# A change to a kernel

A Trainium2 kernel in Tile. Each change is traced through the code before it is run; then its result is given, and at the end why.

## The reference

~~~python
import numpy as np
import jax
import jax.numpy as jnp
def _softmax(x, axis=-1):
    return jax.nn.softmax(x, axis=axis)
def _gelu(x):
    return jax.nn.gelu(x, approximate=True)
def _silu(x):
    return jax.nn.silu(x)
def _sigmoid(x):
    return jax.nn.sigmoid(x)
def _layernorm(x, axis=-1, eps=1e-05):
    m = jnp.mean(x, axis=axis, keepdims=True)
    v = jnp.var(x, axis=axis, keepdims=True)
    return (x - m) / jnp.sqrt(v + eps)
def _scatter_add(tgt, idx, src, axis=0):
    return tgt.at[idx].add(src)
def _segment_sum(src, seg, n):
    return jax.ops.segment_sum(src, seg, n)
kernel_name = 'mk_adaln_d1_jaxref_r4_bd6188'
def setup_inputs(seed: int=0):
    np.random.seed(seed)
    _w = jnp.asarray
    def _L0_attn_setup():
        import jax, jax.numpy as jnp
        import numpy as np
        D_MODEL = 256
        N_HEADS = 16
        SEQ_LEN = 512
        BATCH = 4
        D_HEAD = D_MODEL // N_HEADS
        key = jax.random.key(seed)
        ks = jax.random.split(key, 5)
        s = 1.0 / np.sqrt(D_MODEL)
        x = jax.random.normal(ks[0], (BATCH, SEQ_LEN, D_MODEL), dtype=jnp.float32)
        W_qkv = jax.random.uniform(ks[1], (3 * D_MODEL, D_MODEL), jnp.float32, -s, s)
        b_qkv = jax.random.uniform(ks[2], (3 * D_MODEL,), jnp.float32, -s, s)
        W_o = jax.random.uniform(ks[3], (D_MODEL, D_MODEL), jnp.float32, -s, s)
        b_o = jax.random.uniform(ks[4], (D_MODEL,), jnp.float32, -s, s)
        return {'x': x, 'W_qkv': W_qkv, 'b_qkv': b_qkv, 'W_o': W_o, 'b_o': b_o}
    _L0_attn_in = _L0_attn_setup()
    def _L0_ffn_setup():
        import jax, jax.numpy as jnp
        import numpy as np
        D_MODEL, D_FF, N_EXPERTS, TOP_K = (256, 512, 8, 2)
        B, S = (2, 512)
        key = jax.random.key(seed)
        k1, k2, k3, k4 = jax.random.split(key, 4)
        scale = 0.02
        return {'x': jax.random.normal(k1, (B, S, D_MODEL), dtype=jnp.float32), 'gate_w': jax.random.normal(k2, (D_MODEL, N_EXPERTS), dtype=jnp.float32) * scale, 'w1': jax.random.normal(k3, (N_EXPERTS, D_MODEL, D_FF), dtype=jnp.float32) * scale, 'w2': jax.random.normal(k4, (N_EXPERTS, D_FF, D_MODEL), dtype=jnp.float32) * scale}
    _L0_ffn_in = _L0_ffn_setup()
    _L0_c = _w((lambda *s: np.random.randn(*s).astype(np.float32) * 0.05)(4, 256))
    _L0_wmod = _w((lambda *s: np.random.randn(*s).astype(np.float32) * 0.05)(256, 6 * 256) * 256 ** (-0.5))
    _d = {'L0_attn_x': _L0_attn_in['x'], 'L0_attn_W_qkv': _L0_attn_in['W_qkv'], 'L0_attn_b_qkv': _L0_attn_in['b_qkv'], 'L0_attn_W_o': _L0_attn_in['W_o'], 'L0_attn_b_o': _L0_attn_in['b_o'], 'L0_ffn_gate_w': _L0_ffn_in['gate_w'], 'L0_ffn_w1': _L0_ffn_in['w1'], 'L0_ffn_w2': _L0_ffn_in['w2'], 'L0_c': _L0_c, 'L0_wmod': _L0_wmod}
    _x0 = _d['L0_attn_x']
    _d['L0_attn_x'] = jax.random.normal(jax.random.fold_in(jax.random.key(seed), 1), (4, 1024, 256), dtype=_x0.dtype)
    del _x0
    return _d
def reference(L0_attn_x, L0_attn_W_qkv, L0_attn_b_qkv, L0_attn_W_o, L0_attn_b_o, L0_ffn_gate_w, L0_ffn_w1, L0_ffn_w2, L0_c, L0_wmod):
    def _L0_attn_ref(x, W_qkv, b_qkv, W_o, b_o):
        import jax, jax.numpy as jnp
        import numpy as np
        D_MODEL = 256
        N_HEADS = 16
        SEQ_LEN = 512
        BATCH = 4
        D_HEAD = D_MODEL // N_HEADS
        b, t, d = x.shape
        qkv = x @ W_qkv.T + b_qkv
        qkv = qkv.reshape(b, t, 3, N_HEADS, D_HEAD)
        Q, K, V = jnp.moveaxis(qkv, 2, 0)
        Q = Q.transpose(0, 2, 1, 3)
        K = K.transpose(0, 2, 1, 3)
        V = V.transpose(0, 2, 1, 3)
        scores = jnp.einsum('bhqd,bhkd->bhqk', Q, K) / np.sqrt(D_HEAD)
        causal = jnp.triu(jnp.full((t, t), -jnp.inf, dtype=scores.dtype), k=1)
        attn = jax.nn.softmax(scores + causal, axis=-1)
        O = jnp.einsum('bhqk,bhkd->bhqd', attn, V)
        O = O.transpose(0, 2, 1, 3).reshape(b, t, d)
        return O @ W_o.T + b_o
    def _L0_ffn_ref(x, gate_w, w1, w2):
        import jax, jax.numpy as jnp
        import numpy as np
        D_MODEL, D_FF, N_EXPERTS, TOP_K = (256, 512, 8, 2)
        B, S = (2, 512)
        router_logits = jnp.einsum('bsd,de->bse', x, gate_w)
        top_logits, top_idx = jax.lax.top_k(router_logits, TOP_K)
        top_w = jax.nn.softmax(top_logits, axis=-1)
        combine = jnp.sum(jax.nn.one_hot(top_idx, N_EXPERTS, dtype=x.dtype) * top_w[..., None], axis=-2)
        h = jax.nn.silu(jnp.einsum('bsd,edf->ebsf', x, w1))
        y = jnp.einsum('ebsf,efd->ebsd', h, w2)
        out = jnp.einsum('ebsd,bse->bsd', y, combine)
        return out
    x = L0_attn_x
    mod = (_silu(L0_c) @ L0_wmod).reshape(L0_c.shape[0], 6, 1, -1)
    sa, ca, ga, sb, cb, gb = (mod[:, 0], mod[:, 1], mod[:, 2], mod[:, 3], mod[:, 4], mod[:, 5])
    ga = (2 * (ga >= 0) - 1) * jnp.maximum(jnp.abs(ga), 0.25)
    gb = (2 * (gb >= 0) - 1) * jnp.maximum(jnp.abs(gb), 0.25)
    h = _layernorm(x, axis=-1) * (1 + ca) + sa
    x = x + ga * _L0_attn_ref(h, L0_attn_W_qkv, L0_attn_b_qkv, L0_attn_W_o, L0_attn_b_o)
    h = _layernorm(x, axis=-1) * (1 + cb) + sb
    x = x + gb * _L0_ffn_ref(h, L0_ffn_gate_w, L0_ffn_w1, L0_ffn_w2)
    return x
_drawn_inputs = setup_inputs
def setup_inputs(seed=0):
    import zlib
    import numpy as np
    out = dict(_drawn_inputs(seed))
    spreads = {}
    factors = {'L0_attn_W_qkv': 7.467,
     'L0_attn_b_qkv': 8.0,
     'L0_attn_W_o': 5.903,
     'L0_attn_b_o': 21.513,
     'L0_ffn_gate_w': 4.912,
     'L0_ffn_w1': 4.274,
     'L0_ffn_w2': 4.233,
     'L0_c': 3.062,
     'L0_wmod': 3.011}
    for name, (base, spread) in spreads.items():
        noise = np.random.default_rng([zlib.crc32(name.encode()), seed]).standard_normal(out[name].shape)
        drawn = base * np.exp(spread * noise) if base else spread * noise
        out[name] = jnp.asarray(drawn.astype(out[name].dtype))
    for name, factor in factors.items():
        out[name] = (out[name] * factor).astype(out[name].dtype)
    return out
~~~

## The kernel

This version passes the check below. Parts that the changes do not touch are left out, as marked.

~~~python
from collections import deque
from contextlib import ExitStack
import concourse.bass as bass
import concourse.tile as tile
from concourse import mybir
from concourse.masks import make_identity
from concourse._compat import with_exitstack
F32 = mybir.dt.float32
I32 = mybir.dt.int32
AF = mybir.ActivationFunctionType
ALU = mybir.AluOpType
AX = mybir.AxisListType
PSUM = bass.MemoryType.PSUM
DRAM = bass.MemoryType.DRAM
P = 128
D = 256
NDC = D // P
H = 16
DH = D // H
HW = 32
NQD = H * HW // P
E = 8
FF = 512
NFC = FF // P
BLK = 256
FW = 8
RW = D + 2
EPS = 1e-5
MASKED = -3.0e38
SCALE = 1.0 / DH**0.5
def layer_norm_stats(nc, pool, x_b, eps, tag):
    nt = x_b.shape[1]
    mv = pool.tile([P, nt, 2], F32, tag=f"mv{tag}", name=f"mv{tag}")
    for t in range(nt):
        st = pool.tile([P, 6], F32, tag=f"st{tag}", name=f"st{tag}")
        nc.vector.bn_stats(st, x_b[:, t, :])
        nc.vector.bn_aggr(mv[:, t, :], st)
    ve = pool.tile([P, nt], F32, tag=f"ve{tag}", name=f"ve{tag}")
    nc.vector.tensor_scalar(ve, mv[:, :, 1], EPS, None, ALU.add)
    rs = pool.tile([P, nt], F32, tag=f"rs{tag}", name=f"rs{tag}")
    nc.scalar.activation(rs, mv[:, :, 1], AF.Sqrt, bias=eps)
    nc.vector.reciprocal(rs, rs)
    nw = pool.tile([P, nt], F32, tag=f"nw{tag}", name=f"nw{tag}")
# ... lines 44 to 48 left out
def normalized(nc, pool, x_b, mv, rs, half, tag):
    xn = pool.tile([P, 4, D], F32, tag=f"xn{tag}", name=f"xn{tag}")
    for i in range(4):
        t = 4 * half + i
        nc.vector.tensor_scalar(
            xn[:, i, :], x_b[:, t, :], mv[:, t, 0:1], rs[:, t : t + 1], ALU.subtract, ALU.mult
        )
    return xn
def transposed(nc, ps, xn, dc, ident, out, scale, bias):
    for i in range(4):
        nc.tensor.transpose(ps[:, i * P : (i + 1) * P], xn[:, i, dc * P : (dc + 1) * P], ident)
    nc.scalar.activation(out, ps, AF.Identity, bias=bias, scale=scale)
# ... lines 61 to 78 left out
):
    nc = tc.nc
    B, T, _ = x.shape
    NT = T // P
    NH = T // 512
    NTOK = B * T
    NB = (2 * NTOK - E) // BLK + E
    JUNK = E * NTOK
    const = ctx.enter_context(tc.tile_pool(name="const", bufs=1))
    xpool = ctx.enter_context(tc.tile_pool(name="xpool", bufs=1))
    dram = ctx.enter_context(tc.tile_pool(name="dram", bufs=1, space=DRAM))
    slots = dram.tile([JUNK + BLK, RW], F32, name="slots")
    results = dram.tile([2 * NTOK, D], F32, name="results")
    def ctile(shape, name, dtype=F32):
        return const.tile(shape, dtype, tag=name, name=name)
    xs = [xpool.tile([P, NT, D], F32, tag=f"x{b}", name=f"x{b}") for b in range(B)]
    x_view = x.rearrange("b (t p) d -> b p t d", p=P)
    out_view = out.rearrange("b (t p) d -> b p t d", p=P)
    for h in range(2):
        nc.sync.dma_start(out=xs[0][:, 4 * h : 4 * h + 4, :], in_=x_view[0, :, 4 * h : 4 * h + 4, :])
    ident = ctile([P, P], "ident")
    make_identity(nc, ident)
    sel = ctile([P, 4, HW], "sel")
    nc.gpsimd.memset(sel, 0.0)
    nc.gpsimd.affine_select(
        out=sel, in_=sel, compare_op=ALU.not_equal, fill=1.0, base=-DH,
        pattern=[[-HW, 4], [0, HW]], channel_multiplier=1,
    )
    cmask, kmask = ctile([P, P], "cmask"), ctile([P, P], "kmask")
    for mask, sign in ((cmask, 1), (kmask, -1)):
        nc.gpsimd.memset(mask, 0.0)
        nc.gpsimd.affine_select(
            out=mask, in_=mask, compare_op=ALU.is_ge, fill=MASKED, base=0,
            pattern=[[-sign, P]], channel_multiplier=sign,
        )
    lower, upto = ctile([P, E, E], "lower"), ctile([P, E, E], "upto")
    for mask, op in ((lower, ALU.is_gt), (upto, ALU.is_ge)):
        nc.gpsimd.memset(mask, 1.0)
        nc.gpsimd.affine_select(
            out=mask, in_=mask, compare_op=op, fill=0.0, base=0,
            pattern=[[1, E], [-1, E]], channel_multiplier=0,
        )
    before, ones = ctile([P, P], "before"), ctile([P, P], "ones")
# ... lines 122 to 125 left out
        pattern=[[1, P]], channel_multiplier=-1,
    )
    def counted(pattern, name, base=0, channel=0):
        shape = [P, *(n for _, n in pattern)]
        i = ctile(shape, name + "_i", I32)
        nc.gpsimd.iota(i, pattern=pattern, base=base, channel_multiplier=channel)
        f = ctile(shape, name)
        nc.gpsimd.tensor_copy(f, i)
        return i, f
# ... lines 135 to 139 left out
    cumt = ctile([P, NT + 1, E], "cumt")
    nc.gpsimd.memset(cumt, 0.0)
    eps = ctile([P, 1], "eps")
    nc.gpsimd.memset(eps, EPS)
    negmax = [ctile([P, 4, P], f"negmax{i}") for i in range(NH)]
    for t in negmax:
        nc.gpsimd.memset(t, 0.0)
    gates = ctile([P, B, 2, D], "gates")
    mods2 = ctile([P, B, 2, D], "mods2")
    top_w = ctile([P, B, 2, NT], "top_w")
    modT = ctile([P, 12, B], "modT")
    scale1 = ctile([P, 2, B], "scale1")
    gw = ctile([P, NDC, E], "gw")
    with tc.tile_pool(name="setup", bufs=1) as sp, tc.tile_pool(name="setup2", bufs=2) as sp2, tc.tile_pool(
        name="setup_ps", bufs=2, space=PSUM
    ) as sps:
        sc = sp.tile([P, NDC, B], F32, name="sc")
        nc.scalar.dma_start(out=sc, in_=cT.rearrange("(c p) b -> p c b", p=P))
        wm = sp.tile([P, NDC, 6 * D], F32, name="wm")
        nc.scalar.dma_start(out=wm, in_=wmod.rearrange("(c p) n -> p c n", p=P))
        nc.scalar.activation(sc, sc, AF.Silu)
        ps_m = sps.tile([P, 12, B], F32, name="ps_m")
        for n in range(12):
            for dc in range(NDC):
                nc.tensor.matmul(
                    ps_m[:, n, :], wm[:, dc, n * P : (n + 1) * P], sc[:, dc, :],
# ... lines 166 to 169 left out
        scb = sp.tile([P, NDC, B, P], F32, name="scb")
        nc.vector.tensor_copy(scb, sc.unsqueeze(3).to_broadcast([P, NDC, B, P]))
        for b in range(B):
            ps_g = sps.tile([P, 2, D], F32, name="ps_g")
# ... lines 174 to 179 left out
            g = sp2.tile([P, 2, D], F32, name="g")
            nc.scalar.copy(g, ps_g)
            sg = sp2.tile([P, 2, D], F32, name="sg")
# ... lines 183 to 186 left out
            ps_g = sps.tile([P, 2, D], F32, name="ps_g")
# ... lines 188 to 195 left out
    blank = dram.tile([P * FW, RW], F32, name="blank")
    with tc.tile_pool(name="fill", bufs=1) as fp:
        fill = fp.tile([P, FW, RW], F32, name="fill")
# ... lines 199 to 203 left out
    FILLS = list(range(0, JUNK + BLK, P * FW))
    def fill_slots(r):
        n = min(P * FW, JUNK + BLK - r)
        nc.sync.dma_start(
            out=slots[r : r + n, :].rearrange("(p j) d -> p j d", j=FW),
            in_=blank[0:n, :].rearrange("(p j) d -> p j d", j=FW),
        )
    with ExitStack() as actx:
        def pool(name, bufs, **kw):
            return actx.enter_context(tc.tile_pool(name=name, bufs=bufs, **kw))
        onp = pool("onp", 6)
        nrm = pool("nrm", 2)
        wgp = pool("wgp", 1)
        apool = pool("apool", 1)
        small = pool("small", 3)
        xnp = pool("xnp", 1)
        htp = pool("htp", 2)
        qkp = pool("qkp", 3)
        pp = pool("pp", 4)
        mdp = pool("mdp", 3)
        ps_sc = pool("ps_sc", 3, space=PSUM)
        ps_av = pool("ps_av", 1, space=PSUM)
        ps_mi = pool("ps_mi", 1, space=PSUM)
        def load(ap_in, shape, name, eng=nc.sync):
            t = apool.tile(shape, F32, tag=name, name=name)
            eng.dma_start(out=t, in_=ap_in)
            return t
        wq_s = load(wq.rearrange("(c p) n -> p c n", p=P), [P, NDC, NQD * P], "wq_s")
        wk_s = load(wk.rearrange("(c p) n -> p c n", p=P), [P, NDC, NQD * P], "wk_s")
        wv_s = load(wv.rearrange("(c p) n -> p c n", p=P), [P, NDC, D], "wv_s")
        bq_s = load(bq, [P, NQD], "bq_s", nc.scalar)
        bk_s = load(bk, [P, NQD], "bk_s", nc.scalar)
        bv_s = load(bv.partition_broadcast(P), [P, D], "bv_s", nc.scalar)
        for b in range(1, B):
            nc.sync.dma_start(out=xs[b], in_=x_view[b])
        wo_s = load(wo.rearrange("(q p) n -> p q n", p=P), [P, NQD, D], "wo_s")
        nc.sync.dma_start(out=gw, in_=gate_w.rearrange("(c p) e -> p c e", p=P))
        vaug = [apool.tile([P, NT, H, HW], F32, tag=f"vaug{i}", name=f"vaug{i}") for i in range(2)]
        for v in vaug:
            nc.gpsimd.memset(v[:, :, :, DH:HW], 1.0)
        st = {}
        def misc(early=False):
            if early:
                return ps_sc.tile([P, 2, 512], F32, tag="sc", name="ps_e")[:, 0, :]
            return ps_mi.tile([P, 512], F32, tag="mi", name="ps_mi")
        def ln_pieces(b, early=False):
            def begin():
                st["ln", b] = layer_norm_stats(nc, small, xs[b], eps, "a")
                st["hT", b] = htp.tile([P, NDC, T], F32, tag="hT", name="hT")
            def piece(half, dc):
                def run():
                    if dc == 0:
                        st["xn", b] = normalized(nc, xnp, xs[b], *st["ln", b], half, "a")
                    transposed(
                        nc, misc(early), st["xn", b], dc, ident,
                        st["hT", b][:, dc, half * 512 : (half + 1) * 512],
                        scale1[:, dc, b : b + 1], modT[:, dc, b : b + 1],
                    )
                return run
            return [begin] + [piece(h, dc) for h in range(NH) for dc in range(NDC)]
        def v_pieces(b, early=False):
            def piece(t):
                def run():
                    ps = misc(early)
                    for dc in range(NDC):
                        nc.tensor.matmul(
                            ps[:, 0:D], st["hT", b][:, dc, t * P : (t + 1) * P], wv_s[:, dc, :],
                            start=(dc == 0), stop=(dc == NDC - 1),
                        )
                    nc.vector.tensor_tensor(
                        vaug[b % 2][:, t, :, 0:DH],
                        ps[:, 0:D].rearrange("p (h d) -> p h d", d=DH),
                        bv_s.rearrange("p (h d) -> p h d", d=DH),
                        ALU.add,
                    )
                return run
            return [piece(t) for t in range(NT)]
        def qk_pieces(u, early=False):
            b, qd = divmod(u, NQD)
            def piece(which, half):
                def run():
                    if (which, u) not in st:
                        st[which, u] = qkp.tile([P, T], F32, tag=which, name=which)
                    w = wq_s if which == "qT" else wk_s
                    cols = slice(half * 512, (half + 1) * 512)
                    ps = misc(early)
                    for dc in range(NDC):
                        nc.tensor.matmul(
                            ps, w[:, dc, qd * P : (qd + 1) * P], st["hT", b][:, dc, cols],
                            start=(dc == 0), stop=(dc == NDC - 1),
                        )
                    if which == "qT":
                        nc.vector.tensor_scalar(
                            st[which, u][:, cols], ps, bq_s[:, qd : qd + 1], SCALE, ALU.add, ALU.mult
                        )
                    else:
                        nc.scalar.activation(
                            st[which, u][:, cols], ps, AF.Identity, bias=bk_s[:, qd : qd + 1], scale=1.0
                        )
                return run
            return [piece(w, half) for half in range(NH) for w in ("qT", "kT")]
        m_steps = [(qt, kb) for qt in range(NT) for kb in range(qt // 4 + 1)]
        def m_step(u, i):
            qt, kb = m_steps[i]
            last = kb == qt // 4
            n = (qt % 4 + 1) * P if last else 512
            qT, kT = st["qT", u], st["kT", u]
            for pr in range(2):
                if kb == 0:
                    md = mdp.tile([P, 2, P + 2], F32, tag=f"md{pr}", name=f"md{pr}")
                    st["md", pr] = md, 0
                md, have = st["md", pr]
                ps = ps_sc.tile([P, 2, 512], F32, tag="sc", name="ps_max")
                for jj in range(2):
                    r = HW * (2 * pr + jj)
                    nc.tensor.matmul(
                        ps[:, jj, 0:n], qT[r : r + DH, qt * P : (qt + 1) * P],
                        kT[r : r + DH, kb * 512 : kb * 512 + n], start=True, stop=True,
                    )
                free = n - P if last else n
                if free:
                    nc.vector.tensor_reduce(md[:, :, P + have], ps[:, :, 0:free], AX.X, ALU.max)
                    have += 1
                    st["md", pr] = md, have
                if last:
                    nc.vector.tensor_tensor(
                        md[:, :, 0:P], ps[:, :, free:n], cmask.unsqueeze(1).to_broadcast([P, 2, P]), ALU.add
                    )
                    r = HW * 2 * pr + DH
                    nc.vector.tensor_reduce(
                        negmax[qt // 4][:, qt % 4, r : r + HW + 1 : HW], md[:, :, 0 : P + have],
                        AX.X, ALU.max, negate=True,
                    )
        def max_rows(u, half, early=False):
            def run():
                ps = misc(early)
                for i in range(4):
                    nc.tensor.transpose(ps[:, i * P : (i + 1) * P], negmax[half][:, i, :], ident)
                q = st["qT", u][:, half * 512 : (half + 1) * 512]
                nc.vector.tensor_tensor(q, q, ps, ALU.add)
            return run
        s_steps = [(qb, kt) for qb in range(NH) for kt in range(4 * qb + 4)]
        def s_step(u, i):
            qb, kt = s_steps[i]
            r0 = max(0, kt - 4 * qb) * P
            n = 512 - r0
            qT, kT = st["qT", u], st["kT", u]
            pts = []
            for pr in range(2):
                ps = ps_sc.tile([P, 2, 512], F32, tag="sc", name="ps_s")
                for jj in range(2):
                    r = HW * (2 * pr + jj)
                    nc.tensor.matmul(
                        ps[:, jj, 0:n], kT[r : r + DH + 1, kt * P : (kt + 1) * P],
                        qT[r : r + DH + 1, qb * 512 + r0 : (qb + 1) * 512], start=True, stop=True,
                    )
                if kt >= 4 * qb:
                    nc.vector.tensor_tensor(
                        ps[:, :, 0:P], ps[:, :, 0:P], kmask.unsqueeze(1).to_broadcast([P, 2, P]), ALU.add
                    )
                pt = pp.tile([P, 2, 512], F32, tag="pt", name="pt")
                nc.scalar.activation(pt[:, :, 0:n], ps[:, :, 0:n], AF.Exp)
                pts.append(pt)
            return u, qb, kt, r0, pts
        def av_step(u, qb, kt, r0, pts):
            b, qd = divmod(u, NQD)
            if kt == 0:
                st["av"] = ps_av.tile([P, 512], F32, tag="av", name="av")
            av = st["av"]
            for j in range(4):
                nc.tensor.matmul(
                    av[HW * j : HW * (j + 1), r0:512], vaug[b % 2][:, kt, 4 * qd + j, :],
                    pts[j // 2][:, j % 2, 0 : 512 - r0], start=(kt == 0), stop=(kt == 4 * qb + 3),
                )
            if kt < 4 * qb + 3:
                return None
            ot = nrm.tile([P, 512], F32, tag="ot", name="ot")
            nc.vector.tensor_copy(ot, av)
            def run():
                if ("on", u) not in st:
                    st["on", u] = onp.tile([P, T], F32, tag="on", name="on")
                ps = misc()
                nc.tensor.matmul(ps, sel.rearrange("p j i -> p (j i)"), ot, start=True, stop=True)
                rec = nrm.tile([P, 512], F32, tag="rec", name="rec")
                nc.vector.reciprocal(rec, ps)
                nc.vector.tensor_tensor(st["on", u][:, qb * 512 : (qb + 1) * 512], ot, rec, ALU.mult)
            return run
        def gated_wo(b):
            def run():
                st["wg", b] = wgp.tile([P, NQD, D], F32, tag="wg", name="wg")
                nc.gpsimd.tensor_tensor(
                    st["wg", b], wo_s, gates[:, b, 0:1, :].to_broadcast([P, NQD, D]), ALU.mult
                )
            return run
        def wo_pieces(b):
            def piece(t):
                def run():
                    ps = misc()
                    for qd in range(NQD):
                        nc.tensor.matmul(
                            ps[:, 0:D], st["on", NQD * b + qd][:, t * P : (t + 1) * P], st["wg", b][:, qd, :],
                            start=(qd == 0), stop=(qd == NQD - 1),
                        )
                    nc.vector.tensor_tensor(xs[b][:, t, :], xs[b][:, t, :], ps[:, 0:D], ALU.add)
                return run
            return [piece(t) for t in range(NT)]
        for f in ln_pieces(0, True) + qk_pieces(0, True) + v_pieces(0, True) + qk_pieces(1, True):
            f()
        for i in range(len(m_steps)):
            m_step(0, i)
        max_rows(0, 0, True)()
        NU = B * NQD
        todo = deque([max_rows(0, 1)])
        pending = None
        def finish(av):
            run = av_step(*av)
            if run is not None:
                todo.appendleft(run)
        for u in range(NU):
            b, qd = divmod(u, NQD)
            if qd == 0 and b + 1 < B:
                todo.extend(ln_pieces(b + 1))
            if qd < 2 and b > 0:
                todo.extend(wo_pieces(b - 1)[4 * qd : 4 * qd + 4])
            if qd == 1 and b + 1 < B:
                todo.extend(v_pieces(b + 1))
            if qd == 2:
                todo.append(gated_wo(b))
            if u + 2 < NU:
                todo.extend(qk_pieces(u + 2))
            if u > 1:
                for r in FILLS[3 * (u - 2) : 3 * (u - 1)]:
                    fill_slots(r)
            for i in range(len(s_steps)):
                now = s_step(u, i)
                if u + 1 < NU:
                    m_step(u + 1, i)
                    if m_steps[i][0] == 4 and m_steps[i][1] == 0:
                        todo.appendleft(max_rows(u + 1, 0))
                if pending is not None:
                    finish(pending)
                pending = now
                for _ in range(-(-len(todo) // (len(s_steps) - i))):
                    todo.popleft()()
            if u + 1 < NU:
                todo.appendleft(max_rows(u + 1, 1))
        finish(pending)
        todo.extend(wo_pieces(B - 1))
        while todo:
            todo.popleft()()
    with ExitStack() as ectx:
        def pool(name, bufs, **kw):
            return ectx.enter_context(tc.tile_pool(name=name, bufs=bufs, **kw))
# ... lines 457 to 468 left out
        NJ = BLK // P
        st = {}
        def misc():
            return ps_x.tile([P, 512], F32, tag="x", name="ps_r")
        def route_pieces(b):
            def begin():
                st["ln2"] = layer_norm_stats(nc, rp, xs[b], eps, "b")
                st["hr"] = hrp.tile([P, NT, RW], F32, tag="hr", name="hr")
                st["lg"] = rp.tile([P, NT, E], F32, tag="lg", name="lg")
            def rows(half):
                def run():
                    mv, rs = st["ln2"]
                    for i in range(4):
                        t = 4 * half + i
                        row = st["hr"][:, t, 0:D]
                        nc.vector.scalar_tensor_tensor(
                            row, xs[b][:, t, :], mv[:, t, 0:1], mods2[:, b, 0, :], ALU.subtract, ALU.mult
                        )
                        nc.vector.scalar_tensor_tensor(
                            row, row, rs[:, t : t + 1], mods2[:, b, 1, :], ALU.mult, ALU.add
                        )
                return run
            def turned(half, dc):
                def run():
                    if dc == 0:
                        st["h2T"] = h2p.tile([P, NDC, 512], F32, tag="h2T", name="h2T")
                    ps = misc()
                    for i in range(4):
                        nc.tensor.transpose(
                            ps[:, i * P : (i + 1) * P], st["hr"][:, 4 * half + i, dc * P : (dc + 1) * P], ident
                        )
                    nc.scalar.copy(st["h2T"][:, dc, :], ps)
                return run
            def logits(half):
                def run():
                    ps = misc()
                    for i in range(4):
                        for dc in range(NDC):
                            nc.tensor.matmul(
                                ps[:, i * E : (i + 1) * E], st["h2T"][:, dc, i * P : (i + 1) * P], gw[:, dc, :],
                                start=(dc == 0), stop=(dc == NDC - 1),
                            )
                    nc.vector.tensor_copy(
                        st["lg"][:, 4 * half : 4 * half + 4, :],
                        ps[:, 0 : 4 * E].rearrange("p (i e) -> p i e", e=E),
                    )
# ... lines 515 to 519 left out
        def tmp(name, shape, dtype=F32):
            return rp.tile(shape, dtype, tag=name, name=name)
# ... lines 522 to 571 left out
        def send(b, k):
            hr = st["hr"]
            nc.vector.tensor_copy(hr[:, :, D].bitcast(I32), goes[k][:, b * NT : (b + 1) * NT])
            nc.vector.tensor_copy(hr[:, :, D + 1], top_w[:, b, k, :])
            for t in range(NT):
                sent = nc.gpsimd.indirect_dma_start(
                    out=slots, out_offset=bass.IndirectOffsetOnAxis(ap=st["slot"][:, k, t : t + 1], axis=0),
                    in_=hr[:, t, :], in_offset=None,
                ).ins
                tc.declare_no_dep(sent, group="sent", reason="no two tokens have the same slot")
                tc.add_to_no_dep_group("sent", sent)
# ... lines 583 to 585 left out
        ps = misc()[:, 0:E]
# ... lines 587 to 619 left out
        def fetch(i):
# ... lines 621 to 627 left out
            xb = xbp.tile([P, NJ, RW], F32, tag="xb", name="xb")
            nc.sync.dma_start(out=xb, in_=slots[bass.ds(r, BLK), :].rearrange("(p j) d -> p j d", j=NJ))
            wa = wp.tile([P, NDC, FF], F32, tag="wa", name="wa")
            nc.sync.dma_start(out=wa, in_=w1[bass.ds(e, 1)].rearrange("a (c p) f -> p (a c) f", p=P))
            wb = wp.tile([P, NFC, D], F32, tag="wb", name="wb")
            nc.sync.dma_start(out=wb, in_=w2[bass.ds(e, 1)].rearrange("a (c p) d -> p (a c) d", p=P))
            return xb, wa, wb
        def turned(xb):
            ps = ps_x.tile([P, NDC, BLK], F32, tag="x", name="ps_x")
            for dc in range(NDC):
                for j in range(NJ):
                    nc.tensor.transpose(ps[:, dc, j * P : (j + 1) * P], xb[:, j, dc * P : (dc + 1) * P], ident)
            xt = xtp.tile([P, NDC, BLK], F32, tag="xt", name="xt")
            nc.vector.tensor_copy(xt, ps)
            return xt
        def hidden(xt, w):
            hs = hp.tile([P, NFC, BLK], F32, tag="hs", name="hs")
            for f2 in range(NFC // 2):
                ps = ps_h.tile([P, 2, BLK], F32, tag="h", name="ps_h")
# ... lines 647 to 655 left out
        def answered(xb, hs, w):
            ps = ps_y.tile([P, NJ, D], F32, tag="y", name="ps_y")
# ... lines 658 to 663 left out
            y = yp.tile([P, NJ, D], F32, tag="y", name="y")
# ... lines 665 to 672 left out
        ready, last = None, None
# ... lines 674 to 684 left out
        def results_of(n):
            b, half = divmod(n, 2)
            y = op.tile([P, 2, 4, D], F32, tag="yy", name="yy")
            for k in range(2):
                r = k * NTOK + b * T + half * 512
                (nc.sync, nc.scalar)[k].dma_start(
                    out=y[:, k], in_=results[r : r + 512, :].rearrange("(t p) d -> p t d", p=P)
                )
            return y
# ... lines 694 to 707 left out
def kernel(**inputs):
# ... lines 709 to 712 left out
    def by_head(m):
        padded = np.zeros((H, HW, m.shape[1]), m.dtype)
        padded[:, :DH] = m.reshape(H, DH, -1)
        return padded
    w_qkv, b_qkv = a["attn_W_qkv"], a["attn_b_qkv"][:, None]
    bk = by_head(b_qkv[D : 2 * D])
    bk[:, DH] = 1.0
    wo = by_head(np.ascontiguousarray(a["attn_W_o"].T))
    wo[0, DH] = a["attn_b_o"]
# ... lines 722 to 738 left out
    for name, v in laid.items():
        v = np.ascontiguousarray(v)
        arrays[f"in_{name}_dram"] = v
        args.append(
            nc.dram_tensor(f"in_{name}_dram", v.shape, mybir.dt.from_np(v.dtype), kind="ExternalInput").ap()
        )
    args.append(nc.dram_tensor("out_0_dram", laid["x"].shape, F32, kind="ExternalOutput").ap())
# ... lines 746 to 750 left out
~~~

## The check

Each version is built for the chip and then run in the instruction-level simulator with its race detector on. The run must end, and the outputs must be finite and agree with the reference within bounds. A version can fail by a data race, a semaphore race, a deadlock, NaN or inf, wrong values, a read of memory that it has not written, or a refusal by the build. The simulator fills memory that was never written with NaN and refuses most reads of bytes that still belong to an earlier tile. Tile gives a tile its slot at its first write; tiles of one tag take their slots in the order in which the code first writes them, while other ready work may be reordered; a deadlock over slots is found when the kernel is built. The race detector takes semaphore waits and drains, with what follows from them, as order. Queue order serves between TensorE's matmuls and transposes, except in the row-tile case below; on another engine it does not order a compute instruction's write after an earlier compute instruction's read, whatever the distance. It also counts as data races, when nothing orders them, two engines on one PSUM bank and 32-partition quadrant, reads included; two matmuls from different row tiles of one tiling mode into one bank and quadrant; and two Pool instructions in which different Q7 cores both read or both write the same 16 partitions, the cores being counted from each operand's start partition. A wait on an engine's compute instruction covers its earlier compute instructions. Most reads of SBUF or PSUM bytes last written under another tensor's name are refused, padding included.

## Change 1, to the kernel above

~~~diff
--- before.py
+++ after.py
@@ -98,19 +98,19 @@
         nc.sync.dma_start(out=xs[0][:, 4 * h : 4 * h + 4, :], in_=x_view[0, :, 4 * h : 4 * h + 4, :])
     ident = ctile([P, P], "ident")
     make_identity(nc, ident)
-    sel = ctile([P, 4, HW], "sel")
-    nc.gpsimd.memset(sel, 0.0)
+    extra = ctile([P, 1], "extra")
+    nc.gpsimd.memset(extra, 0.0)
+    for j in range(4):
+        nc.gpsimd.affine_select(
+            out=extra, in_=extra, compare_op=ALU.not_equal, fill=-1.0, base=-HW * j - DH,
+            pattern=[[0, 1]], channel_multiplier=1,
+        )
+    cmask = ctile([P, 512], "cmask")
+    nc.gpsimd.memset(cmask, 0.0)
     nc.gpsimd.affine_select(
-        out=sel, in_=sel, compare_op=ALU.not_equal, fill=1.0, base=-DH,
-        pattern=[[-HW, 4], [0, HW]], channel_multiplier=1,
+        out=cmask[:, 512 - P : 512], in_=cmask[:, 512 - P : 512], compare_op=ALU.is_ge, fill=MASKED,
+        base=0, pattern=[[-1, P]], channel_multiplier=1,
     )
-    cmask, kmask = ctile([P, P], "cmask"), ctile([P, P], "kmask")
-    for mask, sign in ((cmask, 1), (kmask, -1)):
-        nc.gpsimd.memset(mask, 0.0)
-        nc.gpsimd.affine_select(
-            out=mask, in_=mask, compare_op=ALU.is_ge, fill=MASKED, base=0,
-            pattern=[[-sign, P]], channel_multiplier=sign,
-        )
     lower, upto = ctile([P, E, E], "lower"), ctile([P, E, E], "upto")
     for mask, op in ((lower, ALU.is_gt), (upto, ALU.is_ge)):
         nc.gpsimd.memset(mask, 1.0)
@@ -141,15 +141,13 @@
     nc.gpsimd.memset(cumt, 0.0)
     eps = ctile([P, 1], "eps")
     nc.gpsimd.memset(eps, EPS)
-    negmax = [ctile([P, 4, P], f"negmax{i}") for i in range(NH)]
-    for t in negmax:
-        nc.gpsimd.memset(t, 0.0)
     gates = ctile([P, B, 2, D], "gates")
     mods2 = ctile([P, B, 2, D], "mods2")
     top_w = ctile([P, B, 2, NT], "top_w")
     modT = ctile([P, 12, B], "modT")
     scale1 = ctile([P, 2, B], "scale1")
     gw = ctile([P, NDC, E], "gw")
+    wq_s, wk_s = ctile([P, NDC, D], "wq_s"), ctile([P, NDC, D], "wk_s")
     with tc.tile_pool(name="setup", bufs=1) as sp, tc.tile_pool(name="setup2", bufs=2) as sp2, tc.tile_pool(
         name="setup_ps", bufs=2, space=PSUM
     ) as sps:
@@ -157,6 +155,10 @@
         nc.scalar.dma_start(out=sc, in_=cT.rearrange("(c p) b -> p c b", p=P))
         wm = sp.tile([P, NDC, 6 * D], F32, name="wm")
         nc.scalar.dma_start(out=wm, in_=wmod.rearrange("(c p) n -> p c n", p=P))
+        for w, w_s in ((wq, wq_s), (wk, wk_s)):
+            padded = sp2.tile([P, NDC, H, HW], F32, name="padded")
+            nc.sync.dma_start(out=padded, in_=w.rearrange("(c p) (h w) -> p c h w", p=P, w=HW))
+            nc.gpsimd.tensor_copy(w_s.rearrange("p c (h d) -> p c h d", d=DH), padded[:, :, :, 0:DH])
         nc.scalar.activation(sc, sc, AF.Silu)
         ps_m = sps.tile([P, 12, B], F32, name="ps_m")
         for n in range(12):
@@ -211,36 +213,55 @@
     with ExitStack() as actx:
         def pool(name, bufs, **kw):
             return actx.enter_context(tc.tile_pool(name=name, bufs=bufs, **kw))
-        onp = pool("onp", 6)
+        apool = pool("apool", 1)
+        ocp = pool("ocp", 2)
         nrm = pool("nrm", 2)
         wgp = pool("wgp", 1)
-        apool = pool("apool", 1)
         small = pool("small", 3)
         xnp = pool("xnp", 1)
-        htp = pool("htp", 2)
-        qkp = pool("qkp", 3)
-        pp = pool("pp", 4)
-        mdp = pool("mdp", 3)
+        htp = pool("htp", 1)
+        qkc = pool("qkc", 2)
+        pp = pool("pp", 6)
+        mxp = pool("mxp", 3)
+        dnp = actx.enter_context(tc.tile_pool(name="dnp", bufs=3, space=DRAM))
         ps_sc = pool("ps_sc", 3, space=PSUM)
         ps_av = pool("ps_av", 1, space=PSUM)
         ps_mi = pool("ps_mi", 1, space=PSUM)
+        def atile(shape, name):
+            return apool.tile(shape, F32, tag=name, name=name)
         def load(ap_in, shape, name, eng=nc.sync):
-            t = apool.tile(shape, F32, tag=name, name=name)
+            t = atile(shape, name)
             eng.dma_start(out=t, in_=ap_in)
             return t
-        wq_s = load(wq.rearrange("(c p) n -> p c n", p=P), [P, NDC, NQD * P], "wq_s")
-        wk_s = load(wk.rearrange("(c p) n -> p c n", p=P), [P, NDC, NQD * P], "wk_s")
+        bq_s, bk_s = atile([P, 2], "bq_s"), atile([P, 2], "bk_s")
+        for src, dst in ((bq, bq_s), (bk, bk_s)):
+            for a in range(2):
+                for j in range(4):
+                    r = 64 * a + DH * j
+                    nc.scalar.dma_start(out=dst[r : r + DH, :], in_=src[HW * j : HW * j + DH, a : NQD : 2])
         wv_s = load(wv.rearrange("(c p) n -> p c n", p=P), [P, NDC, D], "wv_s")
-        bq_s = load(bq, [P, NQD], "bq_s", nc.scalar)
-        bk_s = load(bk, [P, NQD], "bk_s", nc.scalar)
         bv_s = load(bv.partition_broadcast(P), [P, D], "bv_s", nc.scalar)
         for b in range(1, B):
             nc.sync.dma_start(out=xs[b], in_=x_view[b])
-        wo_s = load(wo.rearrange("(q p) n -> p q n", p=P), [P, NQD, D], "wo_s")
+        wo_s = atile([P, 2, D], "wo_s")
+        for h in range(H):
+            r = DH * (h % 8)
+            nc.sync.dma_start(out=wo_s[r : r + DH, h // 8, :], in_=wo[HW * h : HW * h + DH, :])
+        bo_s = load(wo[DH : DH + 1, :].to_broadcast([P, D]), [P, D], "bo_s")
         nc.sync.dma_start(out=gw, in_=gate_w.rearrange("(c p) e -> p c e", p=P))
-        vaug = [apool.tile([P, NT, H, HW], F32, tag=f"vaug{i}", name=f"vaug{i}") for i in range(2)]
+        vaug = [atile([P, NT, H, HW], f"vaug{i}") for i in range(2)]
         for v in vaug:
             nc.gpsimd.memset(v[:, :, :, DH:HW], 1.0)
+        qTs = [atile([P, T], f"qT{i}") for i in range(3)]
+        kTs = [atile([P, T], f"kT{i}") for i in range(3)]
+        for i in range(3):
+            nc.gpsimd.memset(qTs[i], 0.0)
+            nc.scalar.copy(kTs[i], extra.to_broadcast([P, T]))
+        unused = atile([P, 512], "unused")
+        zrows = dnp.tile([4, T], F32, tag="zrows", name="zrows")
+        zsrc = atile([4, T], "zsrc")
+        nc.gpsimd.memset(zsrc, 0.0)
+        nc.sync.dma_start(out=zrows, in_=zsrc)
         st = {}
         def misc(early=False):
             if early:
@@ -278,95 +299,99 @@
                     )
                 return run
             return [piece(t) for t in range(NT)]
-        def qk_pieces(u, early=False):
-            b, qd = divmod(u, NQD)
+        def qk_pieces(b, c, early=False):
             def piece(which, half):
                 def run():
-                    if (which, u) not in st:
-                        st[which, u] = qkp.tile([P, T], F32, tag=which, name=which)
-                    w = wq_s if which == "qT" else wk_s
+                    if half == 0:
+                        st[which, b, c] = qkc.tile([P, T], F32, tag=which, name=which)
+                    w = wq_s if which == "qc" else wk_s
                     cols = slice(half * 512, (half + 1) * 512)
                     ps = misc(early)
                     for dc in range(NDC):
                         nc.tensor.matmul(
-                            ps, w[:, dc, qd * P : (qd + 1) * P], st["hT", b][:, dc, cols],
+                            ps, w[:, dc, c * P : (c + 1) * P], st["hT", b][:, dc, cols],
                             start=(dc == 0), stop=(dc == NDC - 1),
                         )
-                    if which == "qT":
+                    if which == "qc":
                         nc.vector.tensor_scalar(
-                            st[which, u][:, cols], ps, bq_s[:, qd : qd + 1], SCALE, ALU.add, ALU.mult
+                            st[which, b, c][:, cols], ps, bq_s[:, c : c + 1], SCALE, ALU.add, ALU.mult
                         )
                     else:
                         nc.scalar.activation(
-                            st[which, u][:, cols], ps, AF.Identity, bias=bk_s[:, qd : qd + 1], scale=1.0
+                            st[which, b, c][:, cols], ps, AF.Identity, bias=bk_s[:, c : c + 1], scale=1.0
                         )
                 return run
-            return [piece(w, half) for half in range(NH) for w in ("qT", "kT")]
+            return [piece(w, half) for half in range(NH) for w in ("qc", "kc")]
+        def spread(u):
+            def run():
+                b, qd = divmod(u, NQD)
+                nc.sync.dma_start(out=qTs[u % 3][DH : P : HW, :], in_=zrows)
+                for src, dst in ((st["qc", b, qd // 2], qTs[u % 3]), (st["kc", b, qd // 2], kTs[u % 3])):
+                    for j in range(4):
+                        r = 64 * (qd % 2) + DH * j
+                        nc.sync.dma_start(out=dst[HW * j : HW * j + DH, :], in_=src[r : r + DH, :])
+            return run
         m_steps = [(qt, kb) for qt in range(NT) for kb in range(qt // 4 + 1)]
-        def m_step(u, i):
+        def m_step(u, i, pr):
             qt, kb = m_steps[i]
-            last = kb == qt // 4
+            half = qt // 4
+            last = kb == half
             n = (qt % 4 + 1) * P if last else 512
-            qT, kT = st["qT", u], st["kT", u]
-            for pr in range(2):
-                if kb == 0:
-                    md = mdp.tile([P, 2, P + 2], F32, tag=f"md{pr}", name=f"md{pr}")
-                    st["md", pr] = md, 0
-                md, have = st["md", pr]
-                ps = ps_sc.tile([P, 2, 512], F32, tag="sc", name="ps_max")
-                for jj in range(2):
-                    r = HW * (2 * pr + jj)
-                    nc.tensor.matmul(
-                        ps[:, jj, 0:n], qT[r : r + DH, qt * P : (qt + 1) * P],
-                        kT[r : r + DH, kb * 512 : kb * 512 + n], start=True, stop=True,
-                    )
-                free = n - P if last else n
-                if free:
-                    nc.vector.tensor_reduce(md[:, :, P + have], ps[:, :, 0:free], AX.X, ALU.max)
-                    have += 1
-                    st["md", pr] = md, have
-                if last:
-                    nc.vector.tensor_tensor(
-                        md[:, :, 0:P], ps[:, :, free:n], cmask.unsqueeze(1).to_broadcast([P, 2, P]), ALU.add
-                    )
-                    r = HW * 2 * pr + DH
-                    nc.vector.tensor_reduce(
-                        negmax[qt // 4][:, qt % 4, r : r + HW + 1 : HW], md[:, :, 0 : P + have],
-                        AX.X, ALU.max, negate=True,
-                    )
+            qT, kT = qTs[u % 3], kTs[u % 3]
+            ps = ps_sc.tile([P, 2, 512], F32, tag="sc", name="ps_max")
+            for jj in range(2):
+                r = HW * (2 * pr + jj)
+                nc.tensor.matmul(
+                    ps[:, jj, 0:n], qT[r : r + HW, qt * P : (qt + 1) * P],
+                    kT[r : r + HW, kb * 512 : kb * 512 + n], start=True, stop=True,
+                )
+            if not last:
+                st["mf", pr] = mxp.tile([P, 2], F32, tag=f"mf{pr}", name=f"mf{pr}")
+                nc.vector.tensor_reduce(st["mf", pr], ps, AX.X, ALU.max)
+                return
+            if ("mx", u, half) not in st:
+                st["mx", u, half] = mxp.tile([P, 4, 4], F32, tag="mx", name="mx")
+            for jj in range(2):
+                nc.vector.tensor_tensor_reduce(
+                    out=unused[:, 0:n], in0=ps[:, jj, 0:n], in1=cmask[:, 512 - n : 512], scale=1.0,
+                    scalar=st["mf", pr][:, jj : jj + 1] if kb else MASKED, op0=ALU.add, op1=ALU.max,
+                    accum_out=st["mx", u, half][:, 2 * pr + jj, qt % 4 : qt % 4 + 1],
+                )
         def max_rows(u, half, early=False):
             def run():
-                ps = misc(early)
-                for i in range(4):
-                    nc.tensor.transpose(ps[:, i * P : (i + 1) * P], negmax[half][:, i, :], ident)
-                q = st["qT", u][:, half * 512 : (half + 1) * 512]
-                nc.vector.tensor_tensor(q, q, ps, ALU.add)
+                ps = misc(early)[0:16, 0:P]
+                nc.tensor.transpose(ps, st["mx", u, half].rearrange("p j i -> p (j i)"), ident)
+                rows = mxp.tile([16, P], F32, tag="rows", name="rows")
+                nc.scalar.copy(rows, ps)
+                nc.sync.dma_start(
+                    out=qTs[u % 3][DH : P : HW, half * 512 : (half + 1) * 512], in_=rows
+                )
             return run
         s_steps = [(qb, kt) for qb in range(NH) for kt in range(4 * qb + 4)]
-        def s_step(u, i):
+        def s_step(u, i, pr):
             qb, kt = s_steps[i]
             r0 = max(0, kt - 4 * qb) * P
             n = 512 - r0
-            qT, kT = st["qT", u], st["kT", u]
-            pts = []
-            for pr in range(2):
-                ps = ps_sc.tile([P, 2, 512], F32, tag="sc", name="ps_s")
-                for jj in range(2):
-                    r = HW * (2 * pr + jj)
-                    nc.tensor.matmul(
-                        ps[:, jj, 0:n], kT[r : r + DH + 1, kt * P : (kt + 1) * P],
-                        qT[r : r + DH + 1, qb * 512 + r0 : (qb + 1) * 512], start=True, stop=True,
-                    )
-                if kt >= 4 * qb:
-                    nc.vector.tensor_tensor(
-                        ps[:, :, 0:P], ps[:, :, 0:P], kmask.unsqueeze(1).to_broadcast([P, 2, P]), ALU.add
-                    )
-                pt = pp.tile([P, 2, 512], F32, tag="pt", name="pt")
-                nc.scalar.activation(pt[:, :, 0:n], ps[:, :, 0:n], AF.Exp)
-                pts.append(pt)
-            return u, qb, kt, r0, pts
-        def av_step(u, qb, kt, r0, pts):
+            qT, kT = qTs[u % 3], kTs[u % 3]
+            ps = ps_sc.tile([P, 2, 512], F32, tag="sc", name="ps_s")
+            for jj in range(2):
+                r = HW * (2 * pr + jj)
+                nc.tensor.matmul(
+                    ps[:, jj, 0:n], kT[r : r + HW, kt * P : (kt + 1) * P],
+                    qT[r : r + HW, qb * 512 + r0 : (qb + 1) * 512], start=True, stop=True,
+                )
+            pt = pp.tile([P, 2, 512], F32, tag="pt", name="pt")
+            nc.scalar.activation(pt[:, :, 0:n], ps[:, :, 0:n], AF.Exp)
+            if kt >= 4 * qb:
+                nc.gpsimd.affine_select(
+                    out=pt[:, :, 0:P], in_=pt[:, :, 0:P], compare_op=ALU.is_ge, fill=0.0, base=0,
+                    pattern=[[0, 2], [1, P]], channel_multiplier=-1,
+                )
+            return pt
+        def av_step(u, i, pts):
             b, qd = divmod(u, NQD)
+            qb, kt = s_steps[i]
+            r0 = max(0, kt - 4 * qb) * P
             if kt == 0:
                 st["av"] = ps_av.tile([P, 512], F32, tag="av", name="av")
             av = st["av"]
@@ -376,78 +401,114 @@
                     pts[j // 2][:, j % 2, 0 : 512 - r0], start=(kt == 0), stop=(kt == 4 * qb + 3),
                 )
             if kt < 4 * qb + 3:
-                return None
+                return []
+            cols = slice(qb * 512, (qb + 1) * 512)
             ot = nrm.tile([P, 512], F32, tag="ot", name="ot")
-            nc.vector.tensor_copy(ot, av)
-            def run():
-                if ("on", u) not in st:
-                    st["on", u] = onp.tile([P, T], F32, tag="on", name="on")
-                ps = misc()
-                nc.tensor.matmul(ps, sel.rearrange("p j i -> p (j i)"), ot, start=True, stop=True)
+            nc.scalar.copy(ot, av)
+            if ("oc", b) not in st:
+                st["oc", b] = ocp.tile([P, 2, T], F32, tag="oc", name="oc")
+            oc = st["oc", b][:, qd // 2, :]
+            at = 64 * (qd % 2)
+            sums = nrm.tile([P, 16], F32, tag="sums", name="sums")
+            nc.sync.dma_start(out=sums, in_=ot[DH : P : HW, :])
+            for j in range(4):
+                r = at + DH * j
+                nc.sync.dma_start(out=oc[r : r + DH, cols], in_=ot[HW * j : HW * j + DH, :])
+            def invert():
+                nc.vector.reciprocal(sums, sums)
+                inv = dnp.tile([4, 512], F32, tag="inv", name="inv")
+                nc.sync.dma_start(out=inv.rearrange("j (c i) -> (j c) i", i=16), in_=sums)
                 rec = nrm.tile([P, 512], F32, tag="rec", name="rec")
-                nc.vector.reciprocal(rec, ps)
-                nc.vector.tensor_tensor(st["on", u][:, qb * 512 : (qb + 1) * 512], ot, rec, ALU.mult)
-            return run
+                nc.sync.dma_start(
+                    out=rec[at : at + 64, :], in_=inv.unsqueeze(1).to_broadcast([4, DH, 512])
+                )
+                st["rec", u, qb] = rec
+            def divide():
+                rec = st.pop(("rec", u, qb))
+                nc.gpsimd.tensor_tensor(
+                    oc[at : at + 64, cols], oc[at : at + 64, cols], rec[at : at + 64, :], ALU.mult
+                )
+            return [invert, divide]
         def gated_wo(b):
             def run():
-                st["wg", b] = wgp.tile([P, NQD, D], F32, tag="wg", name="wg")
+                st["wg", b] = wgp.tile([P, 2, D], F32, tag="wg", name="wg")
                 nc.gpsimd.tensor_tensor(
-                    st["wg", b], wo_s, gates[:, b, 0:1, :].to_broadcast([P, NQD, D]), ALU.mult
-                )
+                    st["wg", b], wo_s, gates[:, b, 0:1, :].to_broadcast([P, 2, D]), ALU.mult
+                )
+                bg = wgp.tile([P, D], F32, tag="bg", name="bg")
+                nc.gpsimd.tensor_tensor(bg, bo_s, gates[:, b, 0, :], ALU.mult)
+                for t in range(NT):
+                    nc.gpsimd.tensor_tensor(xs[b][:, t, :], xs[b][:, t, :], bg, ALU.add)
             return run
         def wo_pieces(b):
             def piece(t):
                 def run():
                     ps = misc()
-                    for qd in range(NQD):
+                    for c in range(2):
                         nc.tensor.matmul(
-                            ps[:, 0:D], st["on", NQD * b + qd][:, t * P : (t + 1) * P], st["wg", b][:, qd, :],
-                            start=(qd == 0), stop=(qd == NQD - 1),
+                            ps[:, 0:D], st["oc", b][:, c, t * P : (t + 1) * P], st["wg", b][:, c, :],
+                            start=(c == 0), stop=(c == 1),
                         )
                     nc.vector.tensor_tensor(xs[b][:, t, :], xs[b][:, t, :], ps[:, 0:D], ALU.add)
                 return run
             return [piece(t) for t in range(NT)]
-        for f in ln_pieces(0, True) + qk_pieces(0, True) + v_pieces(0, True) + qk_pieces(1, True):
+        for f in (
+            ln_pieces(0, True) + qk_pieces(0, 0, True) + [spread(0)] + qk_pieces(0, 1, True)
+            + [spread(1)] + v_pieces(0, True)
+        ):
             f()
         for i in range(len(m_steps)):
-            m_step(0, i)
+            for pr in range(2):
+                m_step(0, i, pr)
         max_rows(0, 0, True)()
         NU = B * NQD
         todo = deque([max_rows(0, 1)])
+        soon = deque()
         pending = None
+        step = 0
         def finish(av):
-            run = av_step(*av)
-            if run is not None:
-                todo.appendleft(run)
+            for k, f in enumerate(av_step(*av)):
+                soon.append((step + 2 + 2 * k, f))
         for u in range(NU):
             b, qd = divmod(u, NQD)
+            if u + 2 < NU:
+                todo.append(spread(u + 2))
+            if qd == 0 and b > 0:
+                todo.extend(wo_pieces(b - 1))
             if qd == 0 and b + 1 < B:
                 todo.extend(ln_pieces(b + 1))
-            if qd < 2 and b > 0:
-                todo.extend(wo_pieces(b - 1)[4 * qd : 4 * qd + 4])
             if qd == 1 and b + 1 < B:
+                todo.extend(qk_pieces(b + 1, 0))
+            if qd == 2 and b + 1 < B:
                 todo.extend(v_pieces(b + 1))
-            if qd == 2:
+            if qd == 3 and b + 1 < B:
+                todo.extend(qk_pieces(b + 1, 1))
+            if qd == 1:
                 todo.append(gated_wo(b))
-            if u + 2 < NU:
-                todo.extend(qk_pieces(u + 2))
-            if u > 1:
-                for r in FILLS[3 * (u - 2) : 3 * (u - 1)]:
-                    fill_slots(r)
+            fills = deque(FILLS[3 * (u - 2) : 3 * (u - 1)] if u > 1 else [])
             for i in range(len(s_steps)):
-                now = s_step(u, i)
-                if u + 1 < NU:
-                    m_step(u + 1, i)
-                    if m_steps[i][0] == 4 and m_steps[i][1] == 0:
-                        todo.appendleft(max_rows(u + 1, 0))
+                pts = []
+                for pr in range(2):
+                    pts.append(s_step(u, i, pr))
+                    if u + 1 < NU:
+                        m_step(u + 1, i, 1 - pr)
+                if u + 1 < NU and m_steps[i] == (4, 0):
+                    todo.appendleft(max_rows(u + 1, 0))
                 if pending is not None:
                     finish(pending)
-                pending = now
+                pending = u, i, pts
+                while soon and soon[0][0] <= step:
+                    soon.popleft()[1]()
                 for _ in range(-(-len(todo) // (len(s_steps) - i))):
                     todo.popleft()()
+                if i % 4 == 1 and fills:
+                    fill_slots(fills.popleft())
+                step += 1
             if u + 1 < NU:
                 todo.appendleft(max_rows(u + 1, 1))
         finish(pending)
+        while soon:
+            soon.popleft()[1]()
         todo.extend(wo_pieces(B - 1))
         while todo:
             todo.popleft()()
~~~

### Trace

1. The diff, in order.
 - Constants: `sel` and `kmask` go. `extra` [128,1] and `cmask` [128,512] come.
 - `negmax` goes. `wq_s`, `wk_s` become compact [P,2,256], filled through `padded`.
 - Pools: `onp`, `qkp`, `mdp` go. `ocp`, `qkc`, `mxp` and DRAM `dnp` come, and `htp` drops to one buffer.
 - Loads: `bq_s`, `bk_s`, `wo_s` by 16-row DMAs, plus `bo_s`. `qTs`, `kTs` are three fixed tiles each; `zrows` is a DRAM zero block.
 - `qk_pieces(b, c)` fills `qc`, `kc`; `spread(u)` copies heads into 32-row strips.
 - `m_step` uses `tensor_tensor_reduce` into `mx`; `max_rows` sends maxima by DMA.
 - `s_step` applies Exp first, then masks on Pool.
 - `av_step` returns `invert` and `divide`, queued in `soon`; `wo_pieces` reads `oc`.
 - The main loop reorders `todo`.

2. Constants. `extra` gets -1 where p - 32j - 16 = 0: rows 16, 48, 80, 112. `cmask` columns 384..511 keep 0 where p - c >= 0, else -3e38. For n=128 the slice is 384:512; for n=512 it is all of it, with the triangle last. `m_step` and this mask agree.

3. Compact weights and biases. Column h*16+d of `w_s` puts head 8c+4a+j at row 64a+16j of chunk c. `src[HW*j : HW*j + DH, a : NQD : 2]` gives columns a and a+2, so qd = 2c+a. `wo_s` row 16*(h%8), chunk h//8 agrees. `bo_s` takes row 16 of `wo`, where `wo[0, DH]` holds the bias. Consistent.

4. Are all rows of the 32-row contraction written? `qTs[i]` is zeroed and `kTs[i]` copied from `extra`, all 128 rows. `spread` writes rows 32j..32j+15 and zeros row 32j+16 of q. In `m_step` the extra row gives 0 * -1; after `max_rows` it gives -max. Rows 17..31 stay 0. Closed.

5. Slots. `spread(u+2)` writes tile (u+2)%3 = (u-1)%3, whose last `s_step` came in trip u-1. `qk_pieces(b+1,0)` at qd 1 reuses the `qc` slot of (b,0), last read by `spread(4b+1)` one batch earlier in the order. `hT` of b+1 starts at qd 0 of b, after `qk_pieces(b,1)` in the previous batch. No first write stands before its predecessor's last reader.

6. `max_rows`: `mx` [P,16] transposes to [16,128], row 4j+i, and the DMA writes [4,512], the same linear order j, then 128i+p. `sums` [128,16] from [4,512] follows the same order, and `inv`'s "(j c) i" undoes it. Counts agree (2048). Whether the builder takes unequal shapes is not shown by the lines; the Trainium skill does not say. No failure can be rested on it.

7. Engines. `tensor_tensor_reduce` reads one PSUM tensor and one SBUF tensor, legal under the one-PSUM-input rule on the Trainium skill's PSUM page. Pool's `affine_select` acts on SBUF `pt`, and `divide` on SBUF. `scalar.copy(ot, av)` reads PSUM on ScalarE. No Pool access to PSUM.

8. Exp before the mask. The old lines added `kmask` to `ps` and then ran `AF.Exp`, so a masked score became about -3e38 and gave 0. The new order is `nc.scalar.activation(pt[:, :, 0:n], ps[:, :, 0:n], AF.Exp)`, then `affine_select ... fill=0.0`. The row maximum subtracted covers only allowed keys (`cmask`). Can a later key exceed it by more than about 88.7, where fp32 exp overflows? 
 - W_qkv entries lie within 7.467/16 = 0.467, variance 0.0727; times 256 gives variance 18.6 for q and k, since h is near unit variance. 
 - A score sums 16 products and is scaled by 1/4: standard deviation about 4 * 18.6 / 4 = 18.6. 
 - At query 0 only key 0 is allowed, so the exponent for key k in the first block is s_k - s_0, k up to 127. The largest of 127 is about 2.6 deviations, 48; s_0 varies by another 18.6. The norm of q moves the deviation between roughly 12 and 26. 
 - For a norm at the mean, 88.7 is 4.8 deviations, a few per cent; at 25 it is 3.5, nearer one in five. Averaged, around 5 per cent per head. There are 4 * 16 = 64 such rows, and query 1 and 2 add some. Expected overflows: about three.
 So inf almost surely appears in `pt`, at kt=0, qb=0. The Trainium skill's ScalarE page says Exp of an out-of-range input is clamped or sent to a special value, and nothing there stops fp32 from overflowing to inf in the simulator.

9. Does the inf reach `av`? `affine_select` with [[0,2],[1,P]] and channel -1 keeps c - p >= 0 and fills the rest with 0: a selection, not a product, so the forbidden entries become 0. The output need not carry it, but an inf has been written on the way. The old order never produced one.

10. `soon` against `wo_pieces`. `finish` for u=4b-1 runs at i=0 of u=4b, at step S: `invert` at S+2, `divide` at S+4. For b=1, `todo` holds max_rows, spread, 8 wo pieces, 5 ln pieces: 15. 
 - i=0: ceil(15/12)=2, max_rows and spread. 
 - i=1: ceil(13/11)=2, t0, t1. 
 - i=2: ceil(11/10)=2, t2, t3. 
 - i=3: ceil(9/9)=1, t4. 
 - i=4: `divide` runs from `soon`. 
 Piece t4 reads `oc` columns 512..639, the qb=1 half, one step before `divide` scales heads 12..15. Tile follows code order between these conflicting accesses, so t4 takes undivided values. At b=3 `todo` holds 10, one pops per step, and t4 comes at i=6 or later, after the division. So token tile 4 of batches 0 and 1 has four heads multiplied by their softmax sums. This is certain, finite, and may also flip routing.

11. Remaining places. `gated_wo` at qd 1 adds the gated bias to `xs[b]` after `ln_pieces(b)` and before `wo_pieces(b)`; order is traced by Tile. `fill_slots` still gets FILLS[3(u-2):3(u-1)], at i=1, 5, 9. Both close.

12. Weighing. Two faults stand. The late division is certain and gives wrong values at the end. The unmasked Exp overflows on these inputs with high probability, and does so in the first unit, long before outputs are compared. Since inf on the way counts as a failure, that should be met first; if only outputs were examined, wrong values would follow instead. Forecast: a non-finite value out of Exp.

Verdict before the run: it produces NaN or inf (chance of passing: 4 in 100).

### Result

The version produced NaN or inf.

~~~text
NonfiniteError: dt.float32@ps_s_666_set:[[1024, 128], [1, 1024]]_acted has 137 nonfinite elements, 0.104522705078125%
~~~

## Trying a fix

Step 8 found this: n=512 gives `ps_s_666` its 1024 columns a partition, and 137 Exp results are nonfinite. The forbidden diagonal block needs a bound before `AF.Exp`; a clamp keeps the Pool mask. Step 10's early token tile 4 also needs `wo_pieces` queued behind `ln_pieces`.

~~~diff
--- before.py
+++ after.py
@@ -381,4 +381,6 @@
                     qT[r : r + HW, qb * 512 + r0 : (qb + 1) * 512], start=True, stop=True,
                 )
+            if kt >= 4 * qb:
+                nc.vector.tensor_scalar(ps[:, :, 0:P], ps[:, :, 0:P], 60.0, None, ALU.min)
             pt = pp.tile([P, 2, 512], F32, tag="pt", name="pt")
             nc.scalar.activation(pt[:, :, 0:n], ps[:, :, 0:n], AF.Exp)
@@ -474,8 +476,8 @@
             if u + 2 < NU:
                 todo.append(spread(u + 2))
+            if qd == 0 and b + 1 < B:
+                todo.extend(ln_pieces(b + 1))
             if qd == 0 and b > 0:
                 todo.extend(wo_pieces(b - 1))
-            if qd == 0 and b + 1 < B:
-                todo.extend(ln_pieces(b + 1))
             if qd == 1 and b + 1 < B:
                 todo.extend(qk_pieces(b + 1, 0))
~~~

Allowed exponents are about 0 or less, so 60 changes none; forbidden ones stay finite until `affine_select` zeroes them. With `ln_pieces` first, the 15 entries leave 8 `wo_pieces` after i=3, and `divide` runs at i=4 before any of them. No tile is added. The main risk is the count: 137 is more than step 8's estimate suggests, so a wrong row maximum may be hidden and would show as another nonfinite Exp or wrong values. Chance of passing: 72 in 100.

The patched version passed the check.

The pass confirms that no overflow or hidden row-maximum fault is left that the check meets; it was not run on a chip. The clamp cures the overflow but gives up part of the change: Vector again touches `ps` in diagonal steps, now beside Pool's select. The risk sets 137 against "step 8's estimate", but that counts rows, and 137 counts elements. The reordering was not tested alone; it relies on pop counts.

## Why change 1 failed

The rule is fp32's range, by the code's arithmetic, plus the check's ban on inf on the way: a bound taken over allowed keys says nothing of forbidden ones. Before the change, `kmask` was added to `ps` ahead of Exp.

The second rule is that Tile follows code order between conflicting accesses: a reader traced before `divide` gets undivided values.

On a chip (not run) the excess looks harmless: by the code, the select replaces every forbidden element with 0 before `av_step` reads it. The checker objects to the intermediate.

The trace in hindsight. The forecast was right. Step 8 decided it: `cmask` limits the maximum, yet Exp sees unmasked scores.

Step 12 is unsupported in "does so in the first unit": step 8's own figures, 5 per cent of 64 rows, give about three rows in the whole kernel, and unit 0 has 4 of them, about 0.2. The message does not name the unit either. A row has at most 127 forbidden keys in its block, so 137 in one instruction means at least two rows; the total over the kernel is not shown, so the runs do not settle step 8's estimate.

Step 6 left the builder's acceptance of unequal shapes open; the failing run settles that it built, and the patched version passes with the same DMAs. Step 10's fault recounts correctly: t4 is popped at i=3, `divide` runs at i=4, for batches 0 and 1. The failing run stopped before showing it. The patched version queues `ln_pieces` first, so no run shows that fault alone.

To carry over. When a causal mask moves from before an Exp to after it, check whether the subtracted maximum also covers the masked entries; if it does not, bound their excess against fp32's exp limit of about 88.7, because a later select to zero does not stop the intermediate inf.
